# A change to a kernel

A Trainium2 kernel in Tile for eight cores. Each change is traced through the code before it is run; then its result is given, and at the end why.

## The inputs

From the reference program:

~~~python
kernel_name = 'mk_xattn_ffn_d1_seqx_r4_57e658'
~~~

The reference program's inputs, by name, type and shape, before any split over the cores:

~~~text
x: bfloat16 [4, 512, 256]
ctx_1024: bfloat16 [4, 1601, 256]
L0_xattn_Wq: bfloat16 [256, 256]
L0_xattn_bq: bfloat16 [256]
L0_xattn_Wk: bfloat16 [256, 256]
L0_xattn_bk: bfloat16 [256]
L0_xattn_Wv: bfloat16 [256, 256]
L0_xattn_bv: bfloat16 [256]
L0_xattn_Wo: bfloat16 [256, 256]
L0_xattn_bo: bfloat16 [256]
L0_ffn_gate_w: bfloat16 [8, 256]
L0_ffn_w_up: bfloat16 [8, 768, 256]
L0_ffn_w_down: bfloat16 [8, 256, 384]
L0_ffn_sg_gate: bfloat16 [384, 256]
L0_ffn_sg_up: bfloat16 [384, 256]
L0_ffn_sg_down: bfloat16 [256, 384]
~~~

## The kernel

This version passes the check below.

~~~python
from concourse import bass, mybir
from concourse.masks import make_identity
F32 = mybir.dt.float32
BF = mybir.dt.bfloat16
I32 = mybir.dt.int32
ACTF = mybir.ActivationFunctionType
ALU = mybir.AluOpType
def input_shard_spec():
    b = ("core_a", "core_b")
    return {"x": (b, None, None), "ctx_1024": (b, None, None)}
def kernel(tc, ins, outs):
    nc = tc.nc
    out = outs[0]
    x_d = ins["x"]
    ctx_d = ins["ctx_1024"]
    import contextlib
    with contextlib.ExitStack() as st:
        cst = st.enter_context(tc.sbuf_pool(name="cst", bufs=1))
        wk = st.enter_context(tc.sbuf_pool(name="wk", bufs=2))
        hp = st.enter_context(tc.sbuf_pool(name="hp", bufs=3))
        po = st.enter_context(tc.psum_pool(name="po", bufs=1))
        pa = contextlib.ExitStack()
        ps = pa.enter_context(tc.psum_pool(name="ps", bufs=3))
        ET = mybir.EngineType
        startup = contextlib.ExitStack()
        startup.enter_context(tc.manual_schedule(engines={ET.Pool, ET.PE, ET.DVE, ET.Activation}))
        warm = cst.tile([128, 512], BF, name="warm")
        nc.vector.memset(warm[:], 0.0)
        par_v = nc.vector.snap(nc.vector.partition_id() & 1)
        xa = cst.tile([128, 2, 2, 256], BF, name="xa")
        nc.sync.dma_start(out=xa[:], in_=x_d[0].rearrange("(t p two) d -> p t two d", t=2, p=128, two=2))
        ctxT = cst.tile([128, 2, 512], BF, name="ctxT")
        wnat = {}
        def load_w(n, eng):
            t = cst.tile([128, 2, 256], BF, name="nat" + n)
            eng.dma_start(out=t[:], in_=ins["L0_xattn_" + n].rearrange("(c p) d -> p c d", p=128))
            wnat[n] = t
        load_w("Wk", nc.sync)
        load_w("Wq", nc.sync)
        load_w("Wv", nc.sync)
        nc.sync.dma_start_transpose(out=ctxT[:], in_=ctx_d[0, 0:512, :])
        bqkv = cst.tile([128, 3, 2], BF, name="bqkv")
        bo_bc = cst.tile([128, 256], BF, name="bo_bc")
        gate_n = cst.tile([8, 256], BF, name="gate_n")
        WoT = cst.tile([128, 2, 256], BF, name="WoT")
        nc.sync.dma_start_transpose(out=WoT[:], in_=ins["L0_xattn_Wo"][:, :])
        nc.sync.dma_start(out=bo_bc[:], in_=ins["L0_xattn_bo"][None, :].to_broadcast([128, 256]))
        nc.sync.dma_start(out=gate_n[:], in_=ins["L0_ffn_gate_w"][:, :])
        def load_b(i, n):
            nc.gpsimd.dma_start(out=bqkv[:, i, :], in_=ins["L0_xattn_" + n].rearrange("(c p) -> p c", p=128))
        acw = cst.tile([128, 1], F32, name="acw")
        nc.vector.memset(acw[:], 0.0)
        nc.scalar.activation(out=acw[:], in_=acw[:], func=ACTF.Exp)
        hm = cst.tile([128, 8], F32, name="hm")
        nc.gpsimd.memset(hm[:], 1.0)
        nc.gpsimd.affine_select(out=hm[:], in_=hm[:], compare_op=ALU.is_ge, fill=0.0, base=0,
                                pattern=[[-16, 8]], channel_multiplier=1)
        nc.gpsimd.affine_select(out=hm[:], in_=hm[:], compare_op=ALU.is_ge, fill=0.0, base=15,
                                pattern=[[16, 8]], channel_multiplier=-1)
        hmB = cst.tile([128, 8, 128], BF, name="hmB")
        nc.vector.tensor_copy(out=hmB[:], in_=hm[:].unsqueeze(2).to_broadcast([128, 8, 128]))
        ident = cst.tile([128, 128], BF, name="ident")
        make_identity(nc, ident[:])
        mhalf = cst.tile([128, 2], F32, name="mhalf")
        nc.gpsimd.memset(mhalf[:], -0.5)
        load_b(0, "bk")
        load_b(1, "bq")
        M01 = cst.tile([128, 2, 64], BF, name="M01")
        nc.gpsimd.memset(M01[:], 1.0)
        nc.gpsimd.affine_select(out=M01[:], in_=M01[:], compare_op=ALU.is_ge, fill=0.0, base=0,
                                pattern=[[1, 2], [2, 64]], channel_multiplier=-1)
        PT = [cst.tile([128, 16, 256], BF, name="PT0"), cst.tile([128, 16, 512], BF, name="PT1")]
        V1 = cst.tile([128, 4, 16, 17], BF, name="V1")
        nc.vector.memset(V1[:, :, :, 16:17], 1.0)
        wg, wu, wd = [], [], []
        guT = cst.tile([128, 2, 384], BF, name="sgT")
        uuT = cst.tile([128, 2, 384], BF, name="suT")
        ddT = cst.tile([128, 3, 256], BF, name="sdT")
        nc.sync.dma_start_transpose(out=guT[:], in_=ins["L0_ffn_sg_gate"][:, :])
        nc.sync.dma_start_transpose(out=uuT[:], in_=ins["L0_ffn_sg_up"][:, :])
        nc.sync.dma_start_transpose(out=ddT[:], in_=ins["L0_ffn_sg_down"][:, :])
        wg.append(guT[:, :, :]); wu.append(uuT[:, :, :]); wd.append(ddT[:, :, :])
        upv = ins["L0_ffn_w_up"].rearrange("e r d -> (e r) d")
        dnv = ins["L0_ffn_w_down"].rearrange("e r d -> (e r) d")
        for e in range(0, 8, 2):
            upT = cst.tile([128, 2, 1536], BF, name=f"upT{e}")
            dnT = cst.tile([128, 3, 512], BF, name=f"dnT{e}")
            nc.sync.dma_start_transpose(out=upT[:], in_=upv[e * 768:(e + 2) * 768, :])
            nc.sync.dma_start_transpose(out=dnT[:], in_=dnv[e * 256:(e + 2) * 256, :])
            for k in range(2):
                wg.append(upT[:, :, k * 768:k * 768 + 384])
                wu.append(upT[:, :, k * 768 + 384:k * 768 + 768])
                wd.append(dnT[:, :, k * 256:(k + 1) * 256])
        def layernorm(src, dst, tag):
            mv = wk.tile([128, 2], F32, name="mv", tag="mv" + tag)
            st6 = wk.tile([128, 6], F32, name="st", tag="st" + tag)
            nc.vector.bn_stats(out=st6[:], in_=src)
            yield
            nc.vector.bn_aggr(out=mv[:], in_=st6[:])
            ve = wk.tile([128, 1], F32, name="ve", tag="ve" + tag)
            nc.vector.tensor_scalar(out=ve[:], in0=mv[:, 1:2], scalar1=1e-5, scalar2=None, op0=ALU.add)
            rstd = wk.tile([128, 1], F32, name="rstd", tag="rs" + tag)
            nc.gpsimd.tensor_tensor(out=rstd[:], in0=ve[:], in1=mhalf[:, 0:1], op=ALU.pow)
            yield
            nc.vector.tensor_scalar(out=dst, in0=src, scalar1=mv[:, 0:1], scalar2=rstd[:],
                                    op0=ALU.subtract, op1=ALU.mult)
            yield
        pw = ps.tile([128, 512], F32, name="pw", tag="s")
        def fill(n):
            for _ in range(n):
                nc.tensor.matmul(pw[:], warm[:, 0:128], warm[:], start=True, stop=True)
        WT = {"Wo": WoT}
        def wtrans(n, eng):
            p = ps.tile([128, 2, 256], BF, name="ptr", tag="s")
            for c in range(2):
                for o in range(2):
                    nc.tensor.transpose(p[:, c, o * 128:(o + 1) * 128], wnat[n][:, o, c * 128:(c + 1) * 128], ident[:])
            t = cst.tile([128, 2, 256], BF, name="T" + n)
            if eng is nc.scalar:
                nc.scalar.copy(out=t[:], in_=p[:])
            else:
                nc.vector.tensor_copy(out=t[:], in_=p[:])
            WT[n] = t
        KT = cst.tile([128, 2, 512], BF, name="KT")
        QTs = cst.tile([128, 2, 2, 128], BF, name="QTs")
        QTm = cst.tile([128, 2, 2, 8, 128], BF, name="QTm")
        b32 = cst.tile([128, 2, 2], F32, name="b32")
        def kproj(o):
            p = ps.tile([128, 512], F32, name="pk", tag="s")
            for c in range(2):
                nc.tensor.matmul(p[:], WT["Wk"][:, c, o * 128:(o + 1) * 128], ctxT[:, c, :], start=c == 0, stop=c == 1)
            nc.scalar.activation(out=KT[:, o, :], in_=p[:], func=ACTF.Identity, bias=b32[:, 0, o:o + 1])
        v_t = {}
        def vevac(kt2, eng):
            (eng.copy if eng is nc.scalar else eng.tensor_copy)(
                out=V1[:, 2 * kt2:2 * kt2 + 2, :, 0:16], in_=v_t[kt2][:].rearrange("p k (h d) -> p k h d", h=16))
        def vproj(kt2):
            p = po.tile([128, 2, 256], F32, name="pv", tag="m")
            for k in range(2):
                kt = kt2 * 2 + k
                for c in range(2):
                    nc.tensor.matmul(p[:, k, :], ctxT[:, c, kt * 128:(kt + 1) * 128], WT["Wv"][:, c, :], start=c == 0, stop=c == 1)
            v_t[kt2] = p
        xn = cst.tile([128, 2, 256], BF, name="xn")
        xnT = cst.tile([128, 2, 2, 128], BF, name="xnT")
        xsel = [xa[:, t, bass.ds(par_v, 1), :][:, 0, :] for t in range(2)]
        pq = [None, None]
        def xtrans(t):
            p = (po if t else ps).tile([128, 2, 128], BF, name="pxt", tag="oy" if t else "s")
            for c in range(2):
                nc.tensor.transpose(p[:, c, :], xn[:, t, c * 128:(c + 1) * 128], ident[:])
            nc.vector.tensor_copy(out=xnT[:, t, :, :], in_=p[:])
        def qproj(t):
            pq[t] = (po if t else ps).tile([128, 2, 128], F32, name="pq", tag="oy" if t else "s")
            for o in range(2):
                for c in range(2):
                    nc.tensor.matmul(pq[t][:, o, :], WT["Wq"][:, c, o * 128:(o + 1) * 128], xnT[:, t, c, :], start=c == 0, stop=c == 1)
        def qs(t, o):
            nc.vector.tensor_scalar(out=QTs[:, t, o, :], in0=pq[t][:, o, :], scalar1=b32[:, 1, o:o + 1], scalar2=0.25,
                                    op0=ALU.add, op1=ALU.mult)
        def qm(t, o, m0, eng=nc.vector):
            eng.tensor_tensor(out=QTm[:, t, o, m0:m0 + 4, :], in0=QTs[:, t, o, None, :].to_broadcast([128, 4, 128]),
                                    in1=hmB[:, m0:m0 + 4, :], op=ALU.mult)
        fill(4)
        pw = ps.tile([128, 512], F32, name="pw2", tag="s")
        fill(2)
        ln0 = layernorm(xsel[0], xn[:, 0, :], "a0")
        ln1 = layernorm(xsel[1], xn[:, 1, :], "a1")
        next(ln0)
        next(ln0)
        load_b(2, "bv")
        wtrans("Wk", nc.vector)
        wtrans("Wq", nc.scalar)
        next(ln0)
        next(ln1)
        wtrans("Wv", nc.scalar)
        xtrans(0)
        next(ln1)
        nc.vector.tensor_copy(out=b32[:], in_=bqkv[:, 0:2, :])
        kproj(0)
        qproj(0)
        qs(0, 0)
        qm(0, 0, 0)
        qs(0, 1)
        kproj(1)
        nc.gpsimd.memset(PT[0][:, :, 0:64], 0.0)
        par_p = nc.gpsimd.snap(nc.gpsimd.partition_id() & 1)
        bvT = cst.tile([128, 2, 128], BF, name="bvT")
        nc.gpsimd.tensor_copy(out=bvT[:], in_=bqkv[:, 2, :].unsqueeze(2).to_broadcast([128, 2, 128]))
        nc.gpsimd.memset(PT[1][:, :, 0:64], 0.0)
        xb = cst.tile([128, 2, 256], F32, name="xb")
        for t in range(2):
            nc.gpsimd.tensor_tensor(out=xb[:, t, :], in0=xa[:, t, bass.ds(par_p, 1), :][:, 0, :], in1=bo_bc[:], op=ALU.add)
        o_ps = [None, None]
        s_t = {}
        def korder(t):
            return [1, 0] if t == 0 else [3, 2, 0, 1]
        def heads(t, i):
            return slice(4 * i, 4 * i + 4) if t == 0 else slice(2 * i, 2 * i + 2)
        def scores(t, i):
            s = ps.tile([128, 2, 512], F32, name="s", tag="s")
            s_t[t, i] = s
            for n, kt in enumerate(korder(t)):
                lo = 64 if n == 0 else 0
                c0, c1 = max(0, 128 * n - 64), 128 * n + 64
                for g in range(2):
                    h = (4 * i + 2 * g) if t == 0 else 2 * i + g
                    c, m = h // 8, h % 8
                    lhs = KT[:, c, kt * 128:(kt + 1) * 128]
                    if t == 0:
                        nc.tensor.matmul(s[:, g, 0:384].rearrange("p (h q) -> p h q", h=2)[:, :, c0:c1], lhs,
                                         QTm[:, 0, c, m:m + 2, lo:128], start=True, stop=True)
                    else:
                        nc.tensor.matmul(s[:, g, c0:c1], lhs, QTm[:, 1, c, m, lo:128], start=True, stop=True)
        def soft(t, i):
            s = s_t.pop((t, i))
            P = PT[t][:, heads(t, i), :]
            if t == 0:
                nc.scalar.activation(out=P[:, :, 64:256].rearrange("p (g h) q -> p g h q", g=2),
                                     in_=s[:, :, 0:384].rearrange("p g (h q) -> p g h q", h=2), func=ACTF.Exp)
            else:
                nc.scalar.activation(out=P[:, :, 64:512], in_=s[:, :, 0:448], func=ACTF.Exp)
        def mask(t, i):
            P = PT[t][:, heads(t, i), :]
            D = P[:, :, 64:192].rearrange("p h (b q) -> p h b q", b=2)
            nc.vector.tensor_tensor(out=D, in0=D, in1=M[:, None, None, :].to_broadcast([128, 4 - 2 * t, 2, 64]),
                                                          op=ALU.mult)
        def pv(t, i):
            ko = korder(t)
            for h in range(16)[heads(t, i)]:
                for n, kt in enumerate(ko):
                    nc.tensor.matmul(o_ps[t][:, h, :], PT[t][:, h, 128 * n:128 * n + 128], V1[:, kt, h, :],
                                     start=n == 0, stop=n == len(ko) - 1)
        x1 = [cst.tile([128, 256], F32, name=f"x1_{t}") for t in range(2)]
        xT = [cst.tile([128, 2, 128], BF, name=f"xT{t}") for t in range(2)]
        yacc = [cst.tile([128, 256], F32, name=f"yacc{t}") for t in range(2)]
        comb = [cst.tile([128, 8], F32, name=f"comb{t}") for t in range(2)]
        gT = cst.tile([128, 2, 8], BF, name="gT")
        def gate_trans():
            p = po.tile([128, 2, 8], BF, name="pg", tag="m")
            for c in range(2):
                nc.tensor.transpose(p[:, c, :], gate_n[:, c * 128:(c + 1) * 128], ident[0:8, 0:8])
            nc.vector.tensor_copy(out=gT[:], in_=p[:])
        safe = cst.tile([128, 2], BF, name="safe")
        def post(t, On=None):
            if On is None:
                o = o_ps[t]
                r = wk.tile([128, 16], F32, name="r", tag=f"r{t}")
                nc.vector.reciprocal(out=r[:], in_=o[:, :, 16])
                yield "r"
                On = wk.tile([128, 16, 16], BF, name="On", tag=f"On{t}")
                nc.vector.tensor_tensor(out=On[:], in0=o[:, :, 0:16], in1=r[:].unsqueeze(2).to_broadcast([128, 16, 16]), op=ALU.mult)
                ge = wk.tile([128, 16], F32, name="ge", tag=f"ge{t}")
                nc.vector.tensor_scalar(out=ge[:], in0=r[:], scalar1=1e-25, scalar2=None, op0=ALU.is_ge)
                nc.vector.scalar_tensor_tensor(out=ge[:], in0=r[:], scalar=1e25, in1=ge[:], op0=ALU.is_le, op1=ALU.mult,
                                               accum_out=safe[:, t:t + 1])
                yield "On"
            p = po.tile([128, 2, 128], BF, name="pOT", tag="m")
            Of = On[:].rearrange("p h d -> p (h d)")
            for c in range(2):
                nc.tensor.transpose(p[:, c, :], Of[:, c * 128:(c + 1) * 128], ident[:])
            OT = wk.tile([128, 2, 128], BF, name="OT", tag=f"OT{t}")
            nc.vector.tensor_copy(out=OT[:], in_=p[:])
            yield "OT"
            p = po.tile([128, 256], F32, name="pwo", tag="m")
            for c in range(2):
                nc.tensor.matmul(p[:], bvT[:, c, :], WT["Wo"][:, c, :], start=c == 0, stop=False)
            for c in range(2):
                nc.tensor.matmul(p[:], OT[:, c, :], WT["Wo"][:, c, :], start=False, stop=c == 1)
            nc.vector.tensor_tensor(out=x1[t][:], in0=p[:], in1=xb[:, t, :], op=ALU.add)
            yield "x1"
            x2 = wk.tile([128, 256], BF, name="x2", tag=f"x2_{t}")
            ln = layernorm(x1[t][:], x2[:], f"b{t}")
            next(ln)
            yield "bn"
            next(ln)
            yield "aggr"
            next(ln)
            yield "x2"
            p = po.tile([128, 2, 128], BF, name="px2", tag="m")
            for c in range(2):
                nc.tensor.transpose(p[:, c, :], x2[:, c * 128:(c + 1) * 128], ident[:])
            nc.vector.tensor_copy(out=xT[t][:], in_=p[:])
            yield "xT"
            p = po.tile([128, 8], F32, name="plg", tag="m")
            for c in range(2):
                nc.tensor.matmul(p[:], xT[t][:, c, :], gT[:, c, :], start=c == 0, stop=c == 1)
            yield "lg"
            mx = wk.tile([128, 8], F32, name="mx", tag=f"mx{t}")
            nc.vector.max(out=mx[:], in_=p[:])
            hb = wk.tile([128, 1], F32, name="hb", tag=f"hb{t}")
            nc.vector.tensor_scalar(out=hb[:], in0=mx[:, 0:1], scalar1=mx[:, 1:2], scalar2=-0.5, op0=ALU.add, op1=ALU.mult)
            top = wk.tile([128, 8], F32, name="top", tag=f"top{t}")
            nc.vector.tensor_scalar(out=top[:], in0=p[:], scalar1=mx[:, 1:2], scalar2=0.5, op0=ALU.is_ge, op1=ALU.mult)
            yield "max"
            th = wk.tile([128, 8], F32, name="gth", tag=f"gth{t}")
            nc.scalar.activation(out=th[:], in_=p[:], func=ACTF.Tanh, bias=hb[:])
            nc.vector.scalar_tensor_tensor(out=comb[t][:], in0=th[:], scalar=1.0, in1=top[:], op0=ALU.add, op1=ALU.mult)
            yield "comb"
        y_all = cst.tile([128, 2, 256], BF, name="y_all")
        every = cst.tile([128, 2, 8, 256], BF, name="every")
        y_ps = {}
        h_t = {}
        g_t = {}
        def gu(t, e):
            ss = [pf.tile([128, 512], F32, name="ff", tag="gu", bufs=5) for b in range(2)]
            for b, w in enumerate((wg[e], wu[e])):
                for h in range(3):
                    for c in range(2):
                        nc.tensor.matmul(ss[b][:, h * 128:(h + 1) * 128], w[:, c, h * 128:(h + 1) * 128], xT[t][:, c, :],
                                         start=c == 0, stop=c == 1)
            g_t[t, e] = ss
        def silu(t, e):
            g, u = g_t[t, e]
            sg = hp.tile([128, 384], BF, name="sg", tag="sg")
            nc.scalar.activation(out=sg[:], in_=g[:, 0:384], func=ACTF.Silu)
            g_t[t, e] = sg, u
        def silu2(t, e):
            g, u = g_t[t, e]
            th = hp.tile([128, 384], BF, name="th", tag="th")
            nc.scalar.activation(out=th[:], in_=g[:, 0:384], func=ACTF.Tanh, scale=0.5)
            sg = hp.tile([128, 384], BF, name="sg", tag="sg")
            nc.vector.scalar_tensor_tensor(out=sg[:], in0=th[:], scalar=1.0, in1=g[:, 0:384], op0=ALU.add, op1=ALU.mult)
            g_t[t, e] = sg, u
        def glu(t, e):
            sg, u = g_t.pop((t, e))
            hh = hp.tile([128, 384], BF, name="hh", tag="hh")
            nc.vector.tensor_tensor(out=hh[:], in0=u[:, 0:384], in1=sg[:], op=ALU.mult)
            h_t[t, e] = hh
        def down(t, e):
            y = pf.tile([128, 256], F32, name="y", tag="y") if e % 2 == 0 or (t, e) == (0, 1) else po.tile([128, 256], F32, name="y", tag="oy")
            hh = h_t.pop((t, e))
            for h in range(3):
                nc.tensor.matmul(y[:], hh[:, h * 128:(h + 1) * 128], wd[e][:, h, :], start=h == 0, stop=h == 2)
            y_ps[t, e] = y
        def accum(t, e, s0=1.0):
            sc = s0 if e == 0 else comb[t][:, e - 1:e]
            nc.vector.scalar_tensor_tensor(out=yacc[t][:] if e < 8 else y_all[:, t, :], in0=y_ps.pop((t, e))[:], scalar=sc,
                                           in1=x1[t][:] if e == 0 else yacc[t][:], op0=ALU.mult, op1=ALU.add)
        ones = cst.tile([128, 2], BF, name="ones")
        nc.gpsimd.memset(ones[:], 1.0)
        def count_safe():
            p = po.tile([1, 2], F32, name="pcnt", tag="m")
            nc.tensor.matmul(p[:], ones[:, 0:1], safe[:], start=True, stop=True)
            n_safe = cst.tile([1, 1], I32, name="n_safe")
            with nc.allow_low_precision("counts"):
                nc.vector.reduce_sum(out=n_safe[:], in_=p[:], axis=mybir.AxisListType.X)
            return n_safe
        def exact_attention(t):
            nk = 256 * (t + 1)
            am = cst.tile([128, 2, 512], F32, name="am")
            nc.gpsimd.memset(am[:], 0.0)
            nc.gpsimd.affine_select(out=am[:], in_=am[:], compare_op=ALU.is_ge, fill=-3e38, base=256 * t,
                                    pattern=[[1, 2], [-1, 512]], channel_multiplier=2)
            On = wk.tile([128, 16, 16], BF, name="On", tag=f"On{t}")
            for h in range(16):
                c, m = h // 8, h % 8
                p = pf.tile([128, 512], F32, name="es", tag="gu", bufs=5)
                nc.tensor.matmul(p[:, 0:nk], QTm[:, t, c, m, :], KT[:, c, 0:nk], start=True, stop=True)
                sm = wk.tile([128, 512], F32, name="sm_", tag="esm")
                nc.vector.tensor_tensor(out=sm[:, 0:nk], in0=p[:, 0:nk], in1=am[:, bass.ds(par_v, 1), 0:nk][:, 0, :], op=ALU.add)
                mx = wk.tile([128, 2], F32, name="emx", tag="emx")
                nc.vector.reduce_max(out=mx[:, 0:1], in_=sm[:, 0:nk], axis=mybir.AxisListType.X)
                nc.vector.tensor_scalar(out=mx[:, 1:2], in0=mx[:, 0:1], scalar1=-1.0, scalar2=None, op0=ALU.mult)
                P = wk.tile([128, 512], BF, name="eP", tag="eP")
                rs = wk.tile([128, 2], F32, name="ers", tag="ers")
                nc.scalar.activation(out=P[:, 0:nk], in_=sm[:, 0:nk], func=ACTF.Exp, bias=mx[:, 1:2], accum_out=rs[:, 0:1])
                p = pf.tile([128, 512], BF, name="ept", tag="gu", bufs=5)
                for kt in range(nk // 128):
                    nc.tensor.transpose(p[:, kt * 128:(kt + 1) * 128], P[:, kt * 128:(kt + 1) * 128], ident[:])
                eT = wk.tile([128, 512], BF, name="eT", tag="eT")
                nc.vector.tensor_copy(out=eT[:, 0:nk], in_=p[:, 0:nk])
                p = pf.tile([128, 16], F32, name="eo", tag="gu", bufs=5)
                for kt in range(nk // 128):
                    nc.tensor.matmul(p[:], eT[:, kt * 128:(kt + 1) * 128], V1[:, kt, h, 0:16], start=kt == 0, stop=kt == nk // 128 - 1)
                nc.vector.reciprocal(out=rs[:, 1:2], in_=rs[:, 0:1])
                nc.vector.tensor_scalar(out=On[:, h, :], in0=p[:], scalar1=rs[:, 1:2], scalar2=None, op0=ALU.mult)
            return On
        def fallback(n_ok):
            with tc.If(n_ok < 4096, preferred_fallthrough_block=False):
                for t in range(2):
                    for _ in post(t, exact_attention(t)):
                        pass
                    for e in range(9):
                        gu(t, e)
                        silu(t, e)
                        glu(t, e)
                        down(t, e)
                        accum(t, e)
        def upto(g, *names):
            for name in names:
                while next(g) != name:
                    pass
        steps = [(0, i) for i in range(4)] + [(1, i) for i in range(8)]
        N = len(steps)
        units = [(t, e) for t in range(2) for e in range(9)]
        U = len(units)
        M = cst.tile([128, 64], BF, name="M")
        scores(0, 0)
        next(ln1)
        qm(0, 0, 4)
        xtrans(1)
        scores(0, 1)
        qm(0, 1, 0)
        qproj(1)
        nc.vector.tensor_copy(out=M[:], in_=M01[:, bass.ds(par_v, 1), :])
        scores(0, 2)
        vproj(0)
        posts = [None, None]
        for n, (t, i) in enumerate(steps):
            if n < 9:
                soft(t, i)
            mask(t, i)
            if n == 0:
                qm(0, 1, 4)
                qs(1, 0)
                qs(1, 1)
                for m0 in (0, 4):
                    qm(1, 1, m0, nc.gpsimd)
            if n in (1, 2):
                qm(1, 0, 4 * (n - 1))
            if n + 3 < N:
                scores(*steps[n + 3])
            if n == 1:
                vevac(0, nc.scalar)
                vproj(1)
                o_ps[0] = po.tile([128, 16, 17], F32, name="o0", tag="oy")
            if n == 3:
                vevac(1, nc.scalar)
                gate_trans()
            if n == 10:
                gu(*units[0])
                silu2(*units[0])
                glu(*units[0])
            if n >= 1:
                if steps[n - 1] == (1, 0):
                    o_ps[1] = po.tile([128, 16, 17], F32, name="o1", tag="oy")
                pv(*steps[n - 1])
            if n == 4:
                posts[0] = post(0)
            piece = {4: "On", 5: "OT", 6: "bn", 7: "aggr", 8: "x2", 9: "xT", 10: "lg", 11: "comb"}.get(n)
            if piece:
                upto(posts[0], piece)
            if n == 8:
                for k in range(9, N):
                    soft(*steps[k])
                pa.close()
                pf = st.enter_context(tc.psum_pool(name="pf", bufs=1, reuse_waits="tile"))
        gu(*units[1])
        silu(*units[1])
        pv(*steps[N - 1])
        glu(*units[1])
        posts[1] = post(1)
        upto(posts[1], "On")
        plan = ("OT", "x1", "bn", "aggr", "x2", "xT", "lg", "comb")
        for n in range(U):
            if n + 2 < U:
                gu(*units[n + 2])
                silu(*units[n + 2])
            down(*units[n])
            if n + 2 < U:
                glu(*units[n + 2])
            accum(*units[n], 0.5 if n == 0 else 1.0)
            if n < len(plan):
                upto(posts[1], plan[n])
            if n == len(plan):
                n_safe = count_safe()
            if n == U - 3:
                n_ok = nc.values_load(n_safe[0:1, 0:1], engines=[ET.PE, ET.DVE, ET.Activation, ET.Pool], min_val=0, max_val=4096)
        fallback(n_ok)
        st.enter_context(startup)
        with tc.collective(replica_groups=[list(range(8))], shared_outs=[every[:]], sems=1) as cc:
            (recv,) = cc.sems
            inc = cc.remote_dma_broadcast_einops(every[:], y_all[:], remote_sem=recv, repeat="R p t f -> S p t R f")
            cc.wait_inc(recv, inc, acquire=[every[:]])
        for t, eng in enumerate((nc.sync, nc.scalar)):
            eng.dma_start(out=out[:, 256 * t:256 * t + 256, :].rearrange("b (p two) d -> p b (two d)", two=2),
                          in_=every[:, t, :, :].rearrange("p (b two) d -> p b (two d)", two=2))
~~~

## The check

Each version is built for the chip and then run in the instruction-level simulator with its race detector on. The run must end, and the outputs must be finite and agree with the reference within bounds. A version can fail by a data race, a semaphore race, a deadlock, NaN or inf, wrong values, a read of memory that it has not written, or a refusal by the build. The simulator fills memory that was never written with NaN and refuses most reads of bytes that still belong to an earlier tile. Tile gives a tile its slot at its first write; tiles of one tag take their slots in the order in which the code first writes them, while other ready work may be reordered; a deadlock over slots is found when the kernel is built. The race detector takes semaphore waits and drains, with what follows from them, as order. Queue order serves between TensorE's matmuls and transposes, except in the row-tile case below; on another engine it does not order a compute instruction's write after an earlier compute instruction's read, whatever the distance. It also counts as data races, when nothing orders them, two engines on one PSUM bank and 32-partition quadrant, reads included; two matmuls from different row tiles of one tiling mode into one bank and quadrant; and two Pool instructions in which different Q7 cores both read or both write the same 16 partitions, the cores being counted from each operand's start partition. A wait on an engine's compute instruction covers its earlier compute instructions. Most reads of SBUF or PSUM bytes last written under another tensor's name are refused, padding included.

## Change 1, to the kernel above

~~~diff
--- before.py
+++ after.py
@@ -242,6 +242,12 @@
                 nc.tensor.transpose(p[:, c, :], gate_n[:, c * 128:(c + 1) * 128], ident[0:8, 0:8])
             nc.vector.tensor_copy(out=gT[:], in_=p[:])
         safe = cst.tile([128, 2], BF, name="safe")
+        def check(t):
+            ge = wk.tile([128, 16], F32, name="ge", tag="ge")
+            nc.vector.tensor_scalar(out=ge[:], in0=rsum[t][:], scalar1=1e-25, scalar2=None, op0=ALU.is_ge)
+            nc.vector.scalar_tensor_tensor(out=ge[:], in0=rsum[t][:], scalar=1e25, in1=ge[:], op0=ALU.is_le, op1=ALU.mult,
+                                           accum_out=safe[:, t:t + 1])
+        rsum = [None, None]
         def post(t, On=None):
             if On is None:
                 o = o_ps[t]
@@ -250,10 +256,7 @@
                 yield "r"
                 On = wk.tile([128, 16, 16], BF, name="On", tag=f"On{t}")
                 nc.vector.tensor_tensor(out=On[:], in0=o[:, :, 0:16], in1=r[:].unsqueeze(2).to_broadcast([128, 16, 16]), op=ALU.mult)
-                ge = wk.tile([128, 16], F32, name="ge", tag=f"ge{t}")
-                nc.vector.tensor_scalar(out=ge[:], in0=r[:], scalar1=1e-25, scalar2=None, op0=ALU.is_ge)
-                nc.vector.scalar_tensor_tensor(out=ge[:], in0=r[:], scalar=1e25, in1=ge[:], op0=ALU.is_le, op1=ALU.mult,
-                                               accum_out=safe[:, t:t + 1])
+                rsum[t] = r
                 yield "On"
             p = po.tile([128, 2, 128], BF, name="pOT", tag="m")
             Of = On[:].rearrange("p h d -> p (h d)")
@@ -315,26 +318,19 @@
             sg = hp.tile([128, 384], BF, name="sg", tag="sg")
             nc.scalar.activation(out=sg[:], in_=g[:, 0:384], func=ACTF.Silu)
             g_t[t, e] = sg, u
-        def silu2(t, e):
-            g, u = g_t[t, e]
-            th = hp.tile([128, 384], BF, name="th", tag="th")
-            nc.scalar.activation(out=th[:], in_=g[:, 0:384], func=ACTF.Tanh, scale=0.5)
-            sg = hp.tile([128, 384], BF, name="sg", tag="sg")
-            nc.vector.scalar_tensor_tensor(out=sg[:], in0=th[:], scalar=1.0, in1=g[:, 0:384], op0=ALU.add, op1=ALU.mult)
-            g_t[t, e] = sg, u
         def glu(t, e):
             sg, u = g_t.pop((t, e))
             hh = hp.tile([128, 384], BF, name="hh", tag="hh")
             nc.vector.tensor_tensor(out=hh[:], in0=u[:, 0:384], in1=sg[:], op=ALU.mult)
             h_t[t, e] = hh
         def down(t, e):
-            y = pf.tile([128, 256], F32, name="y", tag="y") if e % 2 == 0 or (t, e) == (0, 1) else po.tile([128, 256], F32, name="y", tag="oy")
+            y = pf.tile([128, 256], F32, name="y", tag="y") if e % 2 == 0 or (t, e) in ((0, 1), (0, 3)) else po.tile([128, 256], F32, name="y", tag="oy")
             hh = h_t.pop((t, e))
             for h in range(3):
                 nc.tensor.matmul(y[:], hh[:, h * 128:(h + 1) * 128], wd[e][:, h, :], start=h == 0, stop=h == 2)
             y_ps[t, e] = y
-        def accum(t, e, s0=1.0):
-            sc = s0 if e == 0 else comb[t][:, e - 1:e]
+        def accum(t, e):
+            sc = 1.0 if e == 0 else comb[t][:, e - 1:e]
             nc.vector.scalar_tensor_tensor(out=yacc[t][:] if e < 8 else y_all[:, t, :], in0=y_ps.pop((t, e))[:], scalar=sc,
                                            in1=x1[t][:] if e == 0 else yacc[t][:], op0=ALU.mult, op1=ALU.add)
         ones = cst.tile([128, 2], BF, name="ones")
@@ -410,29 +406,29 @@
         for n, (t, i) in enumerate(steps):
             if n < 9:
                 soft(t, i)
-            mask(t, i)
             if n == 0:
                 qm(0, 1, 4)
                 qs(1, 0)
+                qm(1, 0, 0)
+            if n != 11:
+                mask(t, i)
+            if n == 1:
                 qs(1, 1)
                 for m0 in (0, 4):
                     qm(1, 1, m0, nc.gpsimd)
-            if n in (1, 2):
-                qm(1, 0, 4 * (n - 1))
+                o_ps[0] = po.tile([128, 16, 17], F32, name="o0", tag="oy")
+            if n == 2:
+                vevac(0, nc.scalar)
+                qm(1, 0, 4)
             if n + 3 < N:
                 scores(*steps[n + 3])
-            if n == 1:
-                vevac(0, nc.scalar)
+            if n == 2:
                 vproj(1)
-                o_ps[0] = po.tile([128, 16, 17], F32, name="o0", tag="oy")
-            if n == 3:
+                pv(*steps[0])
+            if n == 4:
                 vevac(1, nc.scalar)
                 gate_trans()
-            if n == 10:
-                gu(*units[0])
-                silu2(*units[0])
-                glu(*units[0])
-            if n >= 1:
+            if 2 <= n < 10:
                 if steps[n - 1] == (1, 0):
                     o_ps[1] = po.tile([128, 16, 17], F32, name="o1", tag="oy")
                 pv(*steps[n - 1])
@@ -446,23 +442,34 @@
                     soft(*steps[k])
                 pa.close()
                 pf = st.enter_context(tc.psum_pool(name="pf", bufs=1, reuse_waits="tile"))
+            if n == 9:
+                gu(*units[0])
+                silu(*units[0])
+            if n == 10:
+                pv(*steps[9])
+                mask(*steps[11])
+                check(0)
         gu(*units[1])
         silu(*units[1])
-        pv(*steps[N - 1])
+        glu(*units[0])
+        pv(*steps[N - 2])
         glu(*units[1])
         posts[1] = post(1)
-        upto(posts[1], "On")
-        plan = ("OT", "x1", "bn", "aggr", "x2", "xT", "lg", "comb")
+        plan = (None, "On", "OT", "x1", "aggr", "x2", "xT", "lg", "comb")
         for n in range(U):
             if n + 2 < U:
                 gu(*units[n + 2])
                 silu(*units[n + 2])
+            if n == 0:
+                pv(*steps[N - 1])
             down(*units[n])
             if n + 2 < U:
                 glu(*units[n + 2])
-            accum(*units[n], 0.5 if n == 0 else 1.0)
-            if n < len(plan):
+            accum(*units[n])
+            if n < len(plan) and plan[n]:
                 upto(posts[1], plan[n])
+            if n == 2:
+                check(1)
             if n == len(plan):
                 n_safe = count_safe()
             if n == U - 3:
~~~

### Trace

1. The hunks, in order.
 - `check(t)` and `rsum` are new: `wk` tag "ge" (2 slots of [128,16] F32), reading `rsum[t]`, writing `safe[:, t:t+1]`.
 - `post` loses the two `ge` instructions and stores `rsum[t] = r`.
 - `silu2` (hp tag "th") goes.
 - `down` gives (0,3) a `pf` tag "y" tile instead of `po` tag "oy".
 - `accum` loses `s0`.
 - The step loop moves `mask`, `qs(1,1)`, `qm(1,*)`, `vevac`, `vproj(1)`, `gate_trans`, the `pv` calls and `gu(*units[0])`; `mask(*steps[11])` and `check(0)` run at n=10.
 - The tail moves `glu(*units[0])`, `pv` of steps 10 and 11, and the plan of `posts[1]`, which becomes nine entries led by None. `check(1)` runs at n=2.

2. New names. Does `check` read `rsum[t]` before it is set? `rsum[0] = r` runs when `post(0)` reaches "On", at n=4 (`4: "On"`); `check(0)` is at n=10. `rsum[1]` is set at plan index 1; `check(1)` is after `upto` at n=2. In each case `r` is wholly written by `nc.vector.reciprocal(out=r[:], ...)`. Tags r0 and r1 are each allocated once, because the fallback passes `On` and skips that branch, so nothing recycles `r`. Operands are SBUF tiles, and the instructions are the same as in the removed block, with partitions starting at 0. "ge" has two slots and two tiles. Both `safe` columns are written before `count_safe()`, now at n == len(plan) = 9. `n_safe` is loaded at n = U-3 = 15, later. Closed.

3. Scale of the first unit. `silu2` produced (tanh(g/2)+1)·g, twice silu, and the 0.5 in `accum` undid it. Now `silu` gives g·sigmoid(g) and `sc = 1.0 if e == 0`. The two removals agree, and no caller passes `s0`: the loop says `accum(*units[n])`, the fallback `accum(t, e)`. Values are kept.

4. Query side of the step loop, by trips.
 - n=0: `scores(0,3)` reads heads 12 and 14 pairs, c=1, m=4..7, from `qm(0,1,4)` earlier in that trip. `qm(1,0,0)` follows `qs(1,0)`.
 - n=1: `scores(*steps[4])` is (1,0), c=0, m=0,1: written by `qm(1,0,0)`. `qs(1,1)` precedes the two Pool `qm(1,1,m0)` calls.
 - n=2: steps[5]=(1,1), m=2,3: written. `qm(1,0,4)` comes here.
 - n=3: steps[6]=(1,2), m=4,5: written at n=2.
 - n=5: steps[8]=(1,4), heads 8,9, c=1: the Pool calls of n=1.
 All of `QTm[:, 1]` is written before its read. The "s" slots are three: score tile k+3 waits on `soft` of step k, which opens trip k. Closed.

5. Value side and tag "m" (one slot). Sequence: pv tile 0 (`vproj(0)` before the loop), pv tile 1 (n=2), pg (n=4), pOT, pwo, px2, plg of `post(0)`.
 - `vproj(1)` at n=2 waits on `vevac(0)`, traced earlier in the same trip on ScalarE, behind `soft(0,2)`, which needs scores issued before the loop. No cycle.
 - `pv(*steps[0])` at n=2 reads `V1[:, 0:2]` (korder [1,0]), written by `vevac(0)`.
 - `pv` of (1,0) at n=5 reads kt 3, 2, 0, 1; `vevac(1)` is at n=4.
 - `gate_trans` at n=4 follows `vevac(1)` in the code, so its slot is free when `pOT` comes at n=5.
 Closed.

6. Does each step get exactly one mask and one pv, in order? Masks: n=0..10 by `if n != 11`, and step 11 at n=10. Step 11 has its `soft` at n=8, so mask(11) follows it. pv: steps 0 and 1 at n=2, steps 2..8 for n=3..9, step 9 at n=10, step 10 after the loop, step 11 at tail n=0. mask(9) is at n=9, mask(10) at n=10. Twelve of each, each mask before its pv.

7. Tag "oy" (one slot): pxt, pq, o0, o1, then odd y tiles. o0 is first written at n=2, after `qs(1,0)` and `qs(1,1)` have read pq. o1 is first written at n=5; o0 was last read by the `On` multiply at n=4, and `check(0)` reads `r`, not `o`. o1's last writer is pv(11) at tail n=0; `upto "On"` at n=1 reads it. Does an oy tile of `down` precede that? (0,1) and (0,3) use "y", so the first is (0,5) at n=5. Heads inside o0 or o1 still run start to stop one head at a time, so a `start` that clears the bank's written bits, as the Trainium skill's PSUM page describes, never cuts an open group.

8. `gu(0,0)` at n=9. `xT[0]` is written by `upto "xT"`, which stands before `if n == 9`. `pf` was opened at n=8 after `soft` of steps 9..11 was traced, and the last scores were issued at n=8, so every old "s" reader precedes on its queue. Two banks of five are taken. `glu(0)` comes after `gu(1)`, which takes two more; four fit. Tail n=0: tiles five and six, the sixth waiting on `silu(0)`, traced at n=9. Tail n=1: waits on `glu(0)` and `silu(1)`, both before the tail. In general gu(n+2) waits on glu(n-1) and silu(n), both already issued. `sg` and `hh` have three slots: sg3 waits on glu(0), hh3 on down(0); both earlier.

9. Tag "y" (one slot) now holds (0,0), (0,1), (0,2), (0,3), (0,4). Each `down` waits on the preceding `accum`, which VectorE issues at the end of the trip before. Between them VectorE has `glu(n+2)`, fed by a `gu` issued before that `down`, and post pieces whose TensorE work precedes the next trip. At n=0, pv(11) precedes `down(0)` and needs only mask(11). At n=1, reciprocal waits on pv(11), already issued. No ring forms.

10. Plan of `posts[1]`: On n=1, OT 2, x1 3, aggr 4 (passing bn), x2 5, xT 6, lg 7, comb 8. `gu(units[9])` is (1,0), issued at n=7, after `xT[1]` at n=6. `accum(1,0)` at n=9 needs `x1[1]` from n=3; `accum(1,1)` at n=10 needs `comb[1]` from n=8. Tag "m": plg of n=7 is last read at n=8 (tanh, top) before pcnt at n=9. `comb[0]` comes from n=11 of the step loop, ahead of `accum(0,1)`. Each name passed to `upto` is still ahead of the generator, so no StopIteration.

11. Orderings across engines for moved reads are Tile's dependencies on tiles; no hand-made semaphore is touched and the broadcast is unchanged. The two Pool `qm` calls cover all 128 partitions from 0, so each Q7 core keeps its own partitions. Space only shrinks ("th", "ge0", "ge1" leave).

12. No fault was found. The riskiest access is o1's longer life in the single oy slot, with pv(11) now inside the tail; it is closed by `(t, e) in ((0, 1), (0, 3))` and by "On" at plan index 1. The next riskiest, `gu(0,0)` moved to n=9, is closed by `9: "xT"` standing before it. The forecast is a pass.

Verdict before the run: it passes the check (chance of passing: 91 in 100).

### Result

The version passed the check.

## Why change 1 passed

A near version read memory that it had not written, or went out of bounds:

~~~text
concourse.bass_interp.WorkerFailure: Worker process crashed during simulation: 1 (exit code 1), 2 (exit code 1), 3 (exit code 1), 4 (exit code 1), 5 (exit code 1), 6 (exit code 1), 7 (exit code 1), 8 (exit code 1)
Worker 1 raised RuntimeError: Attempt to read data for sbuf tensor xT1_265 (id: 58) accessed memory that's uninitialized
(The other workers' errors are in this exception's `raised`, and on stderr.)
~~~

From that version to this one:

~~~diff
--- before.py
+++ after.py
@@ -456,5 +456,5 @@
         glu(*units[1])
         posts[1] = post(1)
-        plan = (None, "On", "OT", "x1", "bn", "aggr", "x2", "xT", "lg", "comb")
+        plan = (None, "On", "OT", "x1", "aggr", "x2", "xT", "lg", "comb")
         for n in range(U):
             if n + 2 < U:
~~~

The tightest place in the tail's plan is the second query tile's `xT[1]`. `units[9]` is (1,0), and `gu(*units[n + 2])` issues it at tail trip n=7, reading `xT[t][:, c, :]`. Those bytes are written only by `nc.vector.tensor_copy(out=xT[t][:], in_=p[:])` before `yield "xT"`. Tile makes a read wait for writes traced earlier; it cannot wait for one that the code has not yet issued.

Here `plan = (None, "On", "OT", "x1", "aggr", "x2", "xT", "lg", "comb")` puts "xT" at index 6, so the write is traced at the end of trip 6, one trip ahead. Dropping the separate "bn" entry keeps it there: `upto` loops `while next(g) != name`, so the request for "aggr" passes through "bn" as well.

The near version had "bn" as its own entry, which moved "xT" to index 7. In trip 7 `gu(1,0)` stands first and `upto(posts[1], plan[n])` last, so the matmuls read an unwritten tile: the message names `xT1_265`, uninitialized. The later needs also hold now: "comb" comes at trip 8, before `accum(1,1)` at trip 10, and `check(1)` at trip 2 follows "On" at trip 1.

On a chip. No chip run of this version is shown, and a pass in the simulator leaves that open.

The trace in hindsight. Step 10 decided it: "`gu(units[9])` is (1,0), issued at n=7, after `xT[1]` at n=6". The near version's message confirms that this margin is one trip.

Step 4 holds on a recount: "`scores(0,3)` reads heads 12 and 14 pairs, c=1, m=4..7, from `qm(0,1,4)` earlier in that trip" is right, "n=5: steps[8]=(1,4), heads 8,9" is right, and "All of `QTm[:, 1]` is written before its read" follows from the order in which the code issues the `qm` and `scores` calls.

Step 12 ranks "o1's longer life in the single oy slot" as riskiest; the near run points to `xT[1]`, which step 10 had already closed. The pass settles the slot doubts of steps 7 to 9 for the build.

To carry over: when a staged generator is paced by a plan against a loop that prefetches units ahead, find the trip that first reads each staged tile and check that the plan index writing it is an earlier trip, or the same trip where `upto` stands before the read, counting every entry added to or removed from the plan.
